# A change to a kernel

A Trainium2 kernel in raw Bass. Each change is traced through the code before it is run; then its result is given, and at the end why.

## The inputs

From the reference program:

~~~python
kernel_name = 'mk_xattn_ffn_d2_seqx_r4_30d0ad'
~~~

The reference program's inputs, by name, type and shape:

~~~text
x: float32 [4, 1024, 256]
ctx_768: float32 [4, 77, 192]
L0_xattn_Wq: float32 [256, 1024]
L0_xattn_Wk: float32 [192, 1024]
L0_xattn_Wv: float32 [192, 1024]
L0_xattn_Wo: float32 [1024, 256]
L0_xattn_bo: float32 [256]
L0_ffn_gate_w: float32 [8, 256]
L0_ffn_W1: float32 [8, 384, 256]
L0_ffn_W2: float32 [8, 256, 192]
L0_ffn_Ws1: float32 [768, 256]
L0_ffn_Ws2: float32 [256, 384]
L1_xattn_Wq: float32 [256, 256]
L1_xattn_bq: float32 [256]
L1_xattn_Wk: float32 [192, 256]
L1_xattn_bk: float32 [256]
L1_xattn_Wv: float32 [192, 256]
L1_xattn_bv: float32 [256]
L1_xattn_Wo: float32 [256, 256]
L1_xattn_bo: float32 [256]
L1_xattn_ln_gamma: float32 [256]
L1_xattn_ln_beta: float32 [256]
L1_ffn_weight: float32 [256, 256]
L1_ffn_bias: float32 [256]
~~~

## The kernel

This version passes the check below. Parts that the changes do not touch are left out, as marked.

~~~python
from contextlib import ExitStack
import concourse.bass as bass
from concourse import mybir
ALU = mybir.AluOpType
ACT = mybir.ActivationFunctionType
AX_X = mybir.AxisListType.X
F32 = mybir.dt.float32
F32R = mybir.dt.float32r
BF16 = mybir.dt.bfloat16
I32 = mybir.dt.int32
ds = bass.ds
P = 128
D = 256
DC = D // P
B, N = 4, 1024
T = B * N
TB = 512
TJ = TB // P
NBLK = T // TB
# ... lines 20 to 29 left out
def layer_norm_stats(dve, x_tile, stats, mean_var, ready_sem):
    for j in range(TJ):
        dve.bn_stats(stats[:, j, :], x_tile(j))
    dve.drain()
    for j in range(TJ):
        last = dve.bn_aggr(mean_var[:, j, :], stats[:, j, :])
    last.then_inc(ready_sem, 1)
def inverse_std(gp, g, rstd, var, eps_sem, eps_count, ready_sem):
    gp.tensor_tensor(rstd[:, :], var, g["eps"][:, :], ALU.add).then_inc(eps_sem, 1)
    gp.wait_ge(eps_sem, eps_count)
    gp.tensor_tensor(rstd[:, :], rstd[:, :], g["minus_half"][:, :], ALU.pow).then_inc(ready_sem, 1)
# ... lines 41 to 56 left out
def attention0_weights(nc, g, w, ctx):
    sb = lambda name, shape, dt: ctx.enter_context(nc.sbuf_tensor(name, shape, dt))
# ... lines 59 to 65 left out
    with ExitStack() as tmp:
        t = lambda name, shape, dt: tmp.enter_context(nc.sbuf_tensor(name, shape, dt))
        sem = lambda name: tmp.enter_context(nc.semaphore(name))
# ... lines 69 to 84 left out
        with nc.Block() as block:
            @block.sync
            def _(sp):
                sp.dma_start(ctxs[:, :, :], w["ctx_768"].rearrange("b k c -> k b c")).then_inc(ctx_in, 16)
                for dst, src, s in ((wks, w["L0_xattn_Wk"], wk_in), (wvs, w["L0_xattn_Wv"], wv_in)):
                    sp.dma_start(dst[:, :, :], src.rearrange("(c p) n -> p c n", p=CP)).then_inc(s, 16)
                sp.dma_start(wqs[:, :, :], w["L0_xattn_Wq"].rearrange("(c p) n -> p c n", p=P)).then_inc(wq_in, 16)
                sp.dma_start(wos[:, :, :], w["L0_xattn_Wo"].rearrange("(c p) n -> p c n", p=P)).then_inc(wo_in, 16)
                sp.dma_start(g["bo0"][:, :], w["L0_xattn_bo"].partition_broadcast(P)).then_inc(bo_in, 16)
                sp.dma_start(g["x"][:, :, :, :], w["x"].rearrange("b (n p j) d -> p (b n) j d", p=P, j=TJ)).then_inc(x_in, 16)
                sp.wait_ge(bo_in, 16)
                sp.wait_ge(x_in, 16)
            @block.gpsimd
            def _(gp):
                gp.memset(g["ident"][:, :], 0.0).then_inc(ident_zero, 1)
                gp.wait_ge(ident_zero, 1)
                gp.affine_select(out=g["ident"][:, :], in_=g["ident"][:, :], compare_op=ALU.not_equal, fill=1.0,
                                 base=0, pattern=[[-1, P]], channel_multiplier=1).then_inc(ident_done, 1)
                gp.memset(g["minus_half"][:, :], -0.5)
                gp.memset(g["half"][:, :], 0.5)
                gp.memset(g["eps"][:, :], LN_EPS)
                for i in range(2):
                    gp.memset(f32(g["kbd"][i][:, :, :]), 0.0)
                    gp.memset(f32(g["vz"][i][:, :]), 0.0)
            @block.scalar
            def _(act):
# ... lines 111 to 117 left out
                for u in range(2, K_USE):
                    act.wait_ge(bank_mm, u + 1)
                    act.activation(g["wqT"][0][:, 2 * (u - 2):2 * (u - 1), :], bank[u][:, :].rearrange("p (a d) -> p a d", a=2),
                                   ACT.Copy, scale=DH0 ** -0.5).then_inc(bank_hi, 1)
# ... lines 122 to 127 left out
            def _(dve):
# ... lines 129 to 136 left out
                for u in range(2, K_USE):
                    dve.wait_ge(bank_hi, u + 1)
                    pair2 = slice(2 * (u - 2), 2 * (u - 1))
                    dve.scalar_tensor_tensor(g["wqT"][1][:, pair2, :], bank[u][:, :].rearrange("p (a d) -> p a d", a=2),
                                             DH0 ** -0.5, f32(g["wqT"][0][:, pair2, :]), ALU.mult, ALU.subtract).then_inc(bank_lo, 1)
# ... lines 142 to 186 left out
def attention0(nc, g):
    with ExitStack() as ctx:
        sb = lambda name, shape, dt: ctx.enter_context(nc.sbuf_tensor(name, shape, dt))
        sem = lambda name: ctx.enter_context(nc.semaphore(name))
# ... lines 191 to 194 left out
        stats, mean_var, rstd = sb("stats0", [P, TJ, 6], F32), sb("mean_var0", [P, TJ, 2], F32), sb("rstd0", [P, TJ], F32)
# ... lines 196 to 231 left out
        def x_tile(b, blk):
            return lambda j: g["x"][:, ds(b * BPB + blk, 1), j, :].rearrange("p a d -> p (a d)")
        with nc.Block() as block:
            @block.gpsimd
            def _(gp):
                def normalize(b, t):
                    for k in range(NB):
                        gp.wait_ge(inv_ready, b * TB_BANKS + t * NB + k + 1)
                        pr = probs_of(t, k)
                        gp.tensor_tensor(pr, pr, row_inv[t % 2][:, heads(k)].unsqueeze(2).to_broadcast([P, BANK_HEADS[k], KEYS]),
                                         ALU.mult).then_inc(prob_ready, 1)
                def block_rstd(b, blk):
                    gp.wait_ge(mv_ready, b * BPB + blk + 1)
# ... lines 245 to 257 left out
                def batch(b, nxt):
# ... lines 259 to 269 left out
            def _(act):
                def diagonals(b, kind):
                    for half in range(2):
                        r, *dst = diagonal(0, half)
                        act.activation(dst[kind], (g["kT"], g["vT"])[kind][r, :, ds(b * KEYS, KEYS)], ACT.Copy).then_inc(bd_hi, 1)
# ... lines 275 to 284 left out
                def exps(b, t, k):
# ... lines 286 to 290 left out
                    for n, h in enumerate(range(BANK_HEAD0[k], BANK_HEAD0[k] + BANK_HEADS[k])):
                        last = act.activation(prob[t % 2][:, h * KEYS:(h + 1) * KEYS],
                                              score[t % 2][k][:, n * KEYS:(n + 1) * KEYS], ACT.Exp,
                                              bias=neg_max[t % 2][:, h:h + 1])
# ... lines 295 to 326 left out
                def batch(b, nxt):
# ... lines 328 to 347 left out
            def _(dve):
# ... lines 349 to 357 left out
                def norm_of(b, blk):
                    dve.wait_ge(rstd_ready, b * BPB + blk + 1)
# ... lines 360 to 371 left out
                def maxima(b, t, k):
                    dve.wait_ge(score_mm, b * TB_BANKS + t * NB + k + 1)
                    dve.tensor_reduce(neg_max[t % 2][:, heads(k)], scores_of(t, k), AX_X, ALU.max, negate=True).then_inc(max_ready, 1)
                def sums(b, t):
                    for k in range(NB):
                        dve.wait_ge(exp_done, b * TB_BANKS + t * NB + k + 1)
                        dve.tensor_reduce(row_sum[:, heads(k)], probs_of(t, k), AX_X, ALU.add).then_inc(sum_done, 1)
# ... lines 379 to 392 left out
                def add_out(b, t):
# ... lines 394 to 397 left out
                    dve.tensor_tensor(x_tile(b, blk)(j), acc[:, 0:D], x_tile(b, blk)(j), ALU.add).then_inc(out_added, 1)
# ... lines 399 to 422 left out
                def batch(b, nxt):
# ... lines 424 to 456 left out
            def _(pe):
# ... lines 458 to 538 left out
                def batch(b, nxt):
# ... lines 540 to 569 left out
def experts_weights(nc, g, w, ctx):
    sb = lambda name, shape, dt: ctx.enter_context(nc.sbuf_tensor(name, shape, dt))
# ... lines 572 to 574 left out
    g["before"] = sb("before", [P, E, E], F32)
    with ExitStack() as tmp:
        t = lambda name, shape, dt: tmp.enter_context(nc.sbuf_tensor(name, shape, dt))
        sem = lambda name: tmp.enter_context(nc.semaphore(name))
# ... lines 579 to 581 left out
        bank = [tmp.enter_context(nc.psum_tensor(f"w1_bank{i}", [P, 512], F32)) for i in range(8)]
# ... lines 583 to 598 left out
        with nc.Block() as block:
# ... lines 600 to 616 left out
            def _(gp):
                gp.memset(g["before"][:, :, :], 1.0).then_inc(ones_done, 1)
                gp.wait_ge(ones_done, 1)
                gp.affine_select(out=g["before"][:, :, :], in_=g["before"][:, :, :], compare_op=ALU.is_gt, fill=0.0,
                                 base=0, pattern=[[1, E], [-1, E]], channel_multiplier=0)
# ... lines 622 to 644 left out
            def _(act):
                for n, use in enumerate(uses):
                    src, hi = moved(use, n, 0)
                    act.wait_ge(bank_mm, n + 1)
                    act.activation(hi, src, ACT.Copy).then_inc(bank_hi, 1)
            @block.vector
            def _(dve):
                for n, use in enumerate(uses):
                    src, hi = moved(use, n, 0)
                    _, lo = moved(use, n, 1)
                    dve.wait_ge(bank_hi, n + 1)
                    dve.tensor_tensor(lo, src, f32(hi), ALU.subtract).then_inc(bank_lo, 1)
def experts(nc, g, scratch):
    with ExitStack() as ctx:
        sb = lambda name, shape, dt: ctx.enter_context(nc.sbuf_tensor(name, shape, dt))
        pb = lambda name: ctx.enter_context(nc.psum_tensor(name, [P, 512], F32))
        xn = sb("xn1", [P, TJ, D], F32)
        xnT = [[sb(f"xnT1_{s}_{i}", [P, DC, TB], F32R) for i in range(2)] for s in range(2)]
        stats, mean_var, rstd = sb("stats1", [P, TJ, 6], F32), sb("mean_var1", [P, TJ, 2], F32), sb("rstd1", [P, TJ], F32)
# ... lines 664 to 672 left out
        py, pg = [pb(f"py{s}") for s in range(2)], [pb(f"pg{s}") for s in range(2)]
        acc = [pb(f"acc1_{s}") for s in range(2)]
        tr, pgate = pb("tr1"), pb("pgate")
        names = ("mv_ready", "eps_done", "rstd_ready", "xn_ready", "tr_mm", "tr_hi", "tr_lo", "gate_mm", "gmax_done", "logit_ready",
# ... lines 677 to 679 left out
        s = {n: ctx.enter_context(nc.semaphore(n + "1")) for n in names}
# ... lines 681 to 724 left out
        def pe_block(pe, n, par, nxt):
            for c in range(HCH):
                if c + 2 < HCH:
                    pe_up(pe, n, par, c + 2)
                elif nxt:
                    pe_up(pe, n + 1, 1 - par, c + 2 - HCH)
                pe_down(pe, n, c)
                if nxt and c in PE_STEPS:
                    pe_next(pe, n + 1, 1 - par, PE_STEPS.index(c))
# ... lines 734 to 747 left out
        def act_block(act, n, par, nxt):
            for c in range(HCH):
                if c + 1 < HCH:
                    act_silu(act, n, par, c + 1)
                elif nxt:
                    act_silu(act, n + 1, 1 - par, 0)
                act.wait_ge(s["hid_done"], HCH * n + c + 1)
                act.activation(hidT[c % 3][0][:, :], hid[c % 3][:, :], ACT.Copy).then_inc(s["hid_hi"], 1)
                if nxt and c in ACT_STEPS:
                    act_next(act, n + 1, 1 - par, ACT_STEPS.index(c))
        def gp_next(gp, n):
            gp.wait_ge(s["mv_ready"], n + 1)
            inverse_std(gp, g, rstd, mean_var[:, :, 1], s["eps_done"], n + 1, s["rstd_ready"])
        def gp_block(gp, n, par, nxt):
            if nxt:
                gp_next(gp, n + 1)
            gp.wait_ge(s["w_all_in"], 4 * 16 * (n + 1))
            for c in range(SHARED, HCH):
                gp.wait_ge(s["silu_done"], HCH * n + c + 1)
                bank = (HCH * par + c) % 2
                gp.tensor_tensor(gated[bank][:, :], gated[bank][:, :], weight_all[:, c - SHARED, :], ALU.mult).then_inc(s["silu_weighted"], 1)
        def x_tile(n):
            return lambda j: g["x"][:, ds(n, 1), j, :].rearrange("p a d -> p (a d)")
        def dve_next(dve, n, par, part):
            if part == 0:
                layer_norm_stats(dve, x_tile(n), stats, mean_var, s["mv_ready"])
            elif part == 1:
                dve.wait_ge(s["rstd_ready"], n + 1)
                for j in range(TJ):
                    last = dve.tensor_scalar(xn[:, j, :], x_tile(n)(j), mean_var[:, j, 0:1], rstd[:, j:j + 1], ALU.subtract, ALU.mult)
# ... lines 778 to 782 left out
            elif part == 2 + DC:
                dve.wait_ge(s["gate_mm"], 2 * (n + 1))
                logits = pgate[:, 0:TJ * E].rearrange("p (j e) -> p j e", e=E)
                dve.tensor_reduce(gmax[:, :], logits, AX_X, ALU.max).then_inc(s["gmax_done"], 1)
# ... lines 787 to 789 left out
            else:
                dve.wait_ge(s["expv_ready"], n + 1)
                dve.tensor_reduce(gsum[:, :], expv[:, :, :], AX_X, ALU.add).then_inc(s["gsum_done"], 1)
# ... lines 793 to 795 left out
                dve.tensor_tensor(route[:, :, :], expv[:, :, :], ginv[:, :].unsqueeze(2).to_broadcast([P, TJ, E]),
                                  ALU.mult).then_inc(s["route_done"], 1)
# ... lines 798 to 803 left out
                dve.tensor_tensor(tie[:, :, :, :], tie[:, :, :, :], g["before"][:, :, :].unsqueeze(1).to_broadcast([P, TJ, E, E]),
                                  ALU.mult).then_inc(s["tied_done"], 1)
# ... lines 806 to 808 left out
                dve.tensor_reduce(rank[:, :, :], above[:, :, :, :], AX_X, ALU.add).then_inc(s["rank_done"], 1)
                dve.wait_ge(s["rank_done"], n + 1)
                dve.scalar_tensor_tensor(weight[:, :, :], rank[:, :, :], float(TOP_K), route[:, :, :], ALU.is_lt, ALU.mult).then_inc(s["weight_ready"], 1)
        def dve_hidden(dve, n, par, c):
# ... lines 813 to 817 left out
            dve.tensor_tensor(hid[c % 3][:, :], py[bank][:, :], gated[bank][:, :], ALU.mult).then_inc(s["hid_done"], 1)
        def dve_block(dve, n, par, nxt):
# ... lines 820 to 829 left out
            for a in range(2):
                xa = g["x"][:, ds(n, 1), 2 * a:2 * a + 2, :].rearrange("p a j d -> p (a j d)")
                last = dve.tensor_tensor(xa, acc[a][:, :], xa, ALU.add)
            last.then_inc(s["acc_free"], 1)
        def sp_next(sp, n, first):
# ... lines 835 to 841 left out
            for dst, e in ((weight_all[:, 0:ROUTED:3, :], 0), (weight_all[0:half, 1:ROUTED:3, :], 0),
                           (weight_all[half:P, 1:ROUTED:3, :], 1), (weight_all[:, 2:ROUTED:3, :], 1)):
                sp.dma_start(dst, row[e].partition_broadcast(dst.shape[0])).then_inc(s["w_all_in"], 16)
        LOOPS = NBLK // 2 - 1
        with nc.Block() as block:
            @block.sync
            def _(sp):
                sp_next(sp, 0, True)
                with sp.Fori(0, LOOPS) as it:
                    for a in range(2):
                        sp_next(sp, 2 * it + a + 1, False)
                sp_next(sp, NBLK - 1, False)
            @block.gpsimd
            def _(gp):
                gp_next(gp, 0)
                with gp.Fori(0, LOOPS) as it:
                    for a in range(2):
                        gp_block(gp, 2 * it + a, a, True)
                gp_block(gp, NBLK - 2, 0, True)
                gp_block(gp, NBLK - 1, 1, False)
            @block.scalar
            def _(act):
                for part in range(len(ACT_STEPS)):
                    act_next(act, 0, 0, part)
                act_silu(act, 0, 0, 0)
                with act.Fori(0, LOOPS) as it:
                    for a in range(2):
                        act_block(act, 2 * it + a, a, True)
                act_block(act, NBLK - 2, 0, True)
                act_block(act, NBLK - 1, 1, False)
            @block.vector
            def _(dve):
                dve.sem_inc(s["acc_free"], 1)
                dve.sem_inc(s["tr_lo"], 1)
                dve.sem_inc(s["wT_ready"], 1)
                for part in range(len(DVE_STEPS)):
                    dve_next(dve, 0, 0, part)
                dve_hidden(dve, 0, 0, 0)
                with dve.Fori(0, LOOPS) as it:
                    for a in range(2):
                        dve_block(dve, 2 * it + a, a, True)
                dve_block(dve, NBLK - 2, 0, True)
                dve_block(dve, NBLK - 1, 1, False)
            @block.tensor
            def _(pe):
                for part in range(len(PE_STEPS)):
                    pe_next(pe, 0, 0, part)
                for c in range(2):
                    pe_up(pe, 0, 0, c)
                with pe.Fori(0, LOOPS) as it:
                    for a in range(2):
                        pe_block(pe, 2 * it + a, a, True)
                pe_block(pe, NBLK - 2, 0, True)
                pe_block(pe, NBLK - 1, 1, False)
# ... lines 896 to 906 left out
def attention1_weights(nc, g, w, ctx):
    sb = lambda name, shape, dt: ctx.enter_context(nc.sbuf_tensor(name, shape, dt))
# ... lines 909 to 911 left out
    g["vbd"] = [sb(f"vbd{i}", [P, B, DC, C3, CMAX, SLOT], F32R) for i in range(2)]
    g["head_rows"] = sb("head_rows", [P, HH, KEYS], F32)
    g["bq1"], g["bo1"], g["gamma"], g["beta"] = (sb(n, [P, D], F32) for n in ("bq1", "bo1", "gamma", "beta"))
    with ExitStack() as tmp:
        t = lambda name, shape, dt: tmp.enter_context(nc.sbuf_tensor(name, shape, dt))
        sem = lambda name: tmp.enter_context(nc.semaphore(name + "3w"))
        ctxs = t("ctxs1", [KEYS, B, CTX], F32)
# ... lines 919 to 923 left out
        k, ksq, v = (t(n, [KEYS, B, D], F32) for n in ("k1", "k1sq", "v1"))
        vh = [t(f"v1_{i}", [KEYS, B, D], F32R) for i in range(2)]
        knorm, kinv = t("knorm", [KEYS, B], F32), t("kinv", [KEYS, B], F32)
# ... lines 927 to 929 left out
        bank = [tmp.enter_context(nc.psum_tensor(f"w3_bank{i}", [P, 512], F32)) for i in range(8)]
# ... lines 931 to 935 left out
        SPREAD = [(b, c) for b in range(B) for c in range(C3)]
# ... lines 937 to 942 left out
        with nc.Block() as block:
            @block.sync
            def _(sp):
                sp.dma_start(ctxs[:, :, :], w["ctx_768"].rearrange("b k c -> k b c")).then_inc(ctx_in, 16)
                for dst, src, p, s in ((wks, w["L1_xattn_Wk"], CP, wk_in), (wvs, w["L1_xattn_Wv"], CP, wv_in),
                                       (wqs, w["L1_xattn_Wq"], P, wq_in), (wos, w["L1_xattn_Wo"], P, wo_in)):
                    sp.dma_start(dst[:, :, :], src.rearrange("(c p) n -> p c n", p=p)).then_inc(s, 16)
                for dst, src in ((bk, w["L1_xattn_bk"]), (bv, w["L1_xattn_bv"])):
                    sp.dma_start(dst[:, :], src.partition_broadcast(P)).then_inc(bias_in, 16)
                rows = ((g["bq1"], w["L1_xattn_bq"]), (g["bo1"], w["L1_xattn_bo"]), (g["gamma"], w["L1_xattn_ln_gamma"]), (g["beta"], w["L1_xattn_ln_beta"]))
                for dst, src in rows:
                    sp.dma_start(dst[:, :], src.partition_broadcast(P)).then_inc(row_in, 16)
                sp.wait_ge(row_in, 16 * len(rows))
            @block.gpsimd
            def _(gp):
                gp.memset(g["head_rows"][:, :, :], 1.0).then_inc(fill, 1)
                gp.memset(row_head[:, :, :], 1.0).then_inc(fill, 1)
                gp.memset(spread_f[:, HALF:], 0.0).then_inc(fill, 1)
                gp.memset(spread_f[:, 0:HALF], 1.0).then_inc(fill, 1)
                n = ones_where(gp, g["head_rows"][:, :, :], ((0, 1, [[-DH3, HH], [0, KEYS]]), (DH3 - 1, -1, [[DH3, HH], [0, KEYS]])), 0)
                n = ones_where(gp, row_head[:, :, :], ((0, 1, [[P, C3], [-KEYS, HH]]), (KEYS - 1, -1, [[-P, C3], [KEYS, HH]])), n)
                n = ones_where(gp, spread_f[:, 0:HALF], ((0, 1, [[0, HH], [-1, KEYS]]), (0, -1, [[0, HH], [1, KEYS]])), n)
                for i in range(2):
                    gp.memset(f32(g["vbd"][i][:, :, :, :, :, :]), 0.0).then_inc(v_zero, 1)
                gp.wait_ge(norm_out, 1)
                gp.tensor_tensor(knorm[:, :], knorm[:, :], g["half"][0:KEYS, 0:B], ALU.pow).then_inc(norm_pow, 1)
# ... lines 969 to 984 left out
            def _(dve):
# ... lines 986 to 993 left out
                for n, (dst, bias, s) in enumerate(((k, bk, k_out), (k, bk, k_out), (v, bv, v_out), (v, bv, v_out))):
                    dve.wait_ge(mm, 2 + n + 1)
                    a = n % 2
                    dve.tensor_tensor(dst[:, 2 * a:2 * a + 2, :], bank[2 + n][0:KEYS, :].rearrange("p (b d) -> p b d", d=D), two(bias),
                                      ALU.add).then_inc(s, 1)
                dve.wait_ge(k_out, 2)
                dve.tensor_tensor(ksq[:, :, :], k[:, :, :], k[:, :, :], ALU.mult).then_inc(sq_out, 1)
                dve.wait_ge(sq_out, 1)
                dve.tensor_reduce(knorm[:, :], ksq[:, :, :], AX_X, ALU.add).then_inc(norm_out, 1)
# ... lines 1003 to 1007 left out
                dve.tensor_tensor(k[:, :, :], k[:, :, :], kinv[:, :].unsqueeze(2).to_broadcast([KEYS, B, D]), ALU.mult).then_inc(kn_out, 1)
# ... lines 1009 to 1015 left out
                for c, (h0, h1) in enumerate(C3_HEADS):
                    dve.tensor_copy(g["vbd"][0][:, :, :, c, 0:h1 - h0, DH3],
                                    row_head[:, c, h0:h1].unsqueeze(1).unsqueeze(1).to_broadcast([P, B, DC, h1 - h0]))
                for n, (b, c) in enumerate(SPREAD):
                    h0, h1 = C3_HEADS[c]
                    dve.wait_ge(mm, 8 + n + 1)
                    for i in range(2):
                        src = bank[n % 8][:, i * D:(i + 1) * D].rearrange("p (f h d) -> p f h d", f=DC, d=DH3)[:, :, h0:h1, :]
                        keep = row_head[:, c, h0:h1].unsqueeze(1).unsqueeze(3).to_broadcast([P, DC, h1 - h0, DH3])
                        last = dve.tensor_tensor(g["vbd"][i][:, b, :, c, 0:h1 - h0, 0:DH3], src, keep, ALU.mult)
                    last.then_inc(vbd_out, 1)
            @block.tensor
            def _(pe):
                pe.wait_ge(ctx_in, 16)
                for c in range(CC):
                    for b in range(B):
# ... lines 1032 to 1044 left out
                for f in range(DC):
                    for b in range(B):
# ... lines 1047 to 1057 left out
def attention1(nc, g):
    with ExitStack() as ctx:
        sb = lambda name, shape, dt: ctx.enter_context(nc.sbuf_tensor(name, shape, dt))
        pb = lambda name: ctx.enter_context(nc.psum_tensor(name, [P, 512], F32))
        kbd = [sb(f"kbd1_{i}", [P, DC, HH, KEYS], F32R) for i in range(2)]
        xn = sb("xn3", [P, TJ, D], F32)
# ... lines 1064 to 1069 stand in the diff
        qT = [[sb(f"qT{s}_{i}", [P, DC, TB], F32R) for i in range(2)] for s in range(2)]
        prob = [sb(f"prob3_{s}", [P, TB], F32) for s in range(PROB_BUFFERS)]
        probT = [[sb(f"probT3_{s}_{i}", [P, TB], F32R) for i in range(2)] for s in range(PROB_BUFFERS)]
        sums, o = sb("sums3", [P, TJ, H3], F32), sb("o3", [P, TJ, D], F32)
        oT = [sb(f"oT{i}", [P, DC, TB], F32R) for i in range(2)]
        y = sb("y3", [P, TJ, D], F32)
        score = [pb(f"score3_{s}") for s in range(2)]
        acc = [pb(f"acc3_{j}") for j in range(TJ)]
# ... lines 1078 to 1084 stand in the diff
        pair = lambda tile, a: tile[:, 2 * a:2 * a + 2, :]
        banked = lambda bank: bank[:, :].rearrange("p (j d) -> p j d", d=D)
        def is_block(n, *blocks):
            return isinstance(n, int) and n in blocks
        def tr_use(n, kind, dc):
            if kind == 0:
                return (0 if is_block(n, 0) else 6 * n - 2) + dc
            if kind == 1:
                return (2 if is_block(n, 0) else 6 * n) + dc
            return 6 * n + (4 if is_block(n, NBLK - 1) else 8) + dc
        def proj_use(n, kind, a):
            if kind == 0:
                return (0 if is_block(n, 0) else 4 * n - 2) + a
            return 4 * n + (2 if is_block(n, NBLK - 1) else 4) + a
# ... lines 1099 to 1103 left out
        def x_tile(n):
            return lambda j: g["x"][:, ds(n, 1), j, :].rearrange("p a d -> p (a d)")
        def x_block(n):
            return g["x"][:, ds(n, 1), :, :].rearrange("p a j d -> p (a j) d")
        def pe_transpose(pe, n, kind, dc, src):
            use = tr_use(n, kind, dc)
            if not is_block(use, 0):
# ... lines 1111 to 1114 left out
        def pe_project(pe, n, kind, a, xT, weight):
            use = proj_use(n, kind, a)
            if not is_block(use, 0):
# ... lines 1118 to 1138 left out
        def pe_back(pe, n, part):
            if part < 2:
                if part == 0:
                    pe.wait_ge(s["o_ready"], n + 2)
# ... lines 1143 to 1145 left out
        def pe_scores(pe, n, par, batch, c):
            f, cc, rows = chunk(c)
            if cc == 0:
                pe.wait_ge(s["kbd_ready"], DC * batch + f + 1)
                pe.wait_ge(s["tr_lo"], tr_use(n, 1, f) + 1)
            if c >= 2 or not is_block(n, 0):
# ... lines 1152 to 1156 left out
        def pe_values(pe, n, par, batch, c):
# ... lines 1158 to 1160 left out
            if c == 0:
                pe.wait_ge(s["o_ready"], n + 1)
            for j in range(TJ):
                out = acc[j][:, (f * HH + h0) * SLOT:(f * HH + h1) * SLOT]
                for q, (i, k) in enumerate(HI_LO_PASSES):
                    v = g["vbd"][k][0:rows, ds(batch, 1), f, cc, 0:h1 - h0, :].rearrange("p a h d -> p (a h d)")
                    last = pe.matmul(out, probT[slot(par, c)][i][0:rows, j * P:(j + 1) * P], v, start=(c == 0 and q == 0),
                                     stop=(c == NC3 - 1 and q == 2), skip_group_check=True)
# ... lines 1169 to 1175 stand in the diff
                elif nxt and c + 1 == NC3:
                    pe_scores(pe, n + 1, 1 - par, next_batch, 0)
                pe_values(pe, n, par, batch, c)
                if nxt and c + 1 == NC3:
                    pe_scores(pe, n + 1, 1 - par, next_batch, 1)
                if prv and c in PE_BACK:
                    pe_back(pe, n - 1, PE_BACK[c])
                if nxt and c in PE_FRONT:
                    pe_front(pe, n + 1, PE_FRONT[c])
# ... lines 1185 to 1192 left out
        def act_exp(act, n, par, c):
            rows = chunk(c)[2]
            act.wait_ge(s["score_mm"], NC3 * n + c + 1)
            if c >= PROB_BUFFERS or not is_block(n, 0):
                act.wait_ge(s["prob_lo"], NC3 * n + c - PROB_BUFFERS + 1)
            act.activation(prob[slot(par, c)][0:rows, :], score[c % 2][0:rows, :], ACT.Exp, scale=DH3 ** -0.5).then_inc(s["exp_done"], 1)
        def act_hi(act, n, par, c):
            rows = chunk(c)[2]
            act.wait_ge(s["exp_done"], NC3 * n + c + 1)
# ... lines 1202 to 1208 stand in the diff
                act_hi(act, n, par, c)
                if prv and c in (1, 2):
                    act_split(act, n - 1, 2, c - 1, oT)
                if nxt and c in (3, 4):
                    act_split(act, n + 1, 0, c - 3, xnT)
                if nxt and c == 6:
# ... lines 1215 to 1222 stand in the diff
        def dve_stats(dve, n):
            layer_norm_stats(dve, x_tile(n), stats, mean_var, s["mv_ready"])
        def dve_normalize(dve, n):
            dve.wait_ge(s["rstd_ready"], n + 1)
            for j in range(TJ):
                last = dve.tensor_scalar(xn[:, j, :], x_tile(n)(j), mean_var[:, j, 0:1], rstd[:, j:j + 1], ALU.subtract, ALU.mult)
# ... lines 1229 to 1232 left out
        def dve_unit_queries(dve, n, par):
# ... lines 1234 to 1238 left out
            for j in range(TJ):
                last = dve.tensor_scalar(qn[:, j, :], qp[par][:, j, :], qinv[:, j:j + 1], None, ALU.mult)
            last.then_inc(s["qn_ready"], 1)
        def dve_keys(dve, batch, f):
            for i in range(2):
                keys = f32(g["k1T"][i][:, f, ds(batch * KEYS, KEYS)]).unsqueeze(1).to_broadcast([P, HH, KEYS])
                last = dve.tensor_tensor(kbd[i][:, f, :, :], keys, g["head_rows"][:, :, :], ALU.mult)
            last.then_inc(s["kbd_ready"], 1)
        def dve_outputs(dve, n):
# ... lines 1248 to 1251 left out
            last.then_inc(s["sums_done"], 1)
            dve.wait_ge(s["sums_done"], n + 1)
            for j in range(TJ):
                last = dve.tensor_tensor(o[:, j, :].rearrange("p (h d) -> p h d", d=DH3), slots[j][:, :, 0:DH3],
                                         sums[:, j, :].unsqueeze(2).to_broadcast([P, H3, DH3]), ALU.mult)
            last.then_inc(s["o_ready"], 1)
# ... lines 1258 to 1262 left out
        def dve_y_stats(dve, n):
            dve.wait_ge(s["proj_out"], proj_use(n, 1, 1) + 1)
            layer_norm_stats(dve, lambda j: y[:, j, :], y_stats, y_mean_var, s["y_mv"])
        def dve_gamma(dve, n):
            dve.wait_ge(s["y_rstd"], n + 1)
            for j in range(TJ):
                last = dve.scalar_tensor_tensor(y[:, j, :], y[:, j, :], y_mean_var[:, j, 0:1], g["gamma"][:, :], ALU.subtract, ALU.mult)
            last.then_inc(s["y_gamma"], 1)
        def dve_update(dve, n):
            dve.wait_ge(s["y_gamma"], n + 1)
# ... lines 1273 to 1279 stand in the diff
                rows = chunk(c)[2]
                dve.wait_ge(s["prob_hi"], NC3 * n + c + 1)
                dve.tensor_tensor(probT[slot(par, c)][1][0:rows, :], prob[slot(par, c)][0:rows, :], f32(probT[slot(par, c)][0][0:rows, :]),
                                  ALU.subtract).then_inc(s["prob_lo"], 1)
                if c == 0 and par == 0:
                    dve_keys(dve, batch, 1)
                if nxt and c == 0:
                    dve_stats(dve, n + 1)
                if prv and c in (1, 2):
# ... lines 1289 to 1294 stand in the diff
                    dve_residual(dve, n - 1, 1 - par, c - 3)
                if nxt and c in (5, 6):
                    dve_queries(dve, n + 1, 1 - par, c - 5)
                if nxt and par == 1 and c == 7:
                    dve_keys(dve, next_batch, 0)
                if prv and c == 5:
                    dve_y_stats(dve, n - 1)
                if prv and c == 6:
                    dve_gamma(dve, n - 1)
                if nxt and c == 7:
                    dve_unit_queries(dve, n + 1, 1 - par)
                if nxt and c in (8, 9):
# ... lines 1307 to 1312 stand in the diff
        def gp_root(gp, n):
            gp.wait_ge(s["ssq_done"], n + 1)
# ... lines 1315 to 1317 left out
        def gp_beta(gp, n):
            gp.wait_ge(s["xn_ready"], n + 1)
            gp.tensor_tensor(x_block(n), x_block(n), four_tiles(g["beta"]), ALU.add).then_inc(s["beta_added"], 1)
# ... lines 1321 to 1342 stand in the diff
                gp_ln(gp, 0)
                gp_root(gp, 0)
# ... lines 1345 to 1351 stand in the diff
                    act_split(act, 0, 0, dc, xnT)
                act_squares(act, 0, 0)
                for dc in range(DC):
                    act_split(act, 0, 1, dc, qT[0])
                act_exp(act, 0, 0, 0)
# ... lines 1357 to 1362 stand in the diff
                dve_stats(dve, 0)
                dve_keys(dve, 0, 0)
# ... lines 1365 to 1371 left out
                    dve_split(dve, 0, 1, dc, qT[0])
                each_block(dve, dve_block)
# ... lines 1374 to 1384 stand in the diff
                    pe_front(pe, 0, part)
                for c in range(2):
                    pe_scores(pe, 0, 0, 0, c)
                each_block(pe, pe_block)
                for part in range(4):
                    pe_back(pe, NBLK - 1, part)
# ... lines 1391 to 1396 left out
def quantize_step(dve, step, q, e, v, scale):
    if step == 0:
        return dve.tensor_scalar(q, v, scale, FP8_MAX, ALU.mult, ALU.min)
    if step == 1:
        return dve.tensor_scalar(e.bitcast(I32), q.bitcast(I32), EXPONENT_BITS, None, ALU.bitwise_and)
    if step == 2:
        return dve.tensor_scalar(e, e, FP8_MIN_NORMAL, ROUND_AT, ALU.max, ALU.mult)
# ... lines 1404 to 1460 stand in the diff
        pb = lambda name: ctx.enter_context(nc.psum_tensor(name, [P, 512], F32))
        ws, we, wq = (sb(n, [P, DC, D], F32) for n in ("ffn_ws", "ffn_we", "ffn_wq"))
        wqT = sb("ffn_wqT", [P, DC, D], BF16)
        bias = sb("ffn_bias", [P, D], F32)
# ... lines 1465 to 1473 left out
        names = ("w_in", "bias_in", "amax_done", "small_mm", "limit_done", "wq_step", "wq_mm",
                 "wqT_out", "q_step", "q_ready", "tr_mm", "qT_out", "mm", "z_out", "x_done", "stored")
        s = {n: ctx.enter_context(nc.semaphore(n + "4")) for n in names}
        with nc.Block() as block:
            @block.sync
            def _(sp):
                sp.dma_start(ws[:, :, :], w["L1_ffn_weight"].rearrange("(c p) d -> p c d", p=P)).then_inc(s["w_in"], 16)
                sp.dma_start(bias[:, :], w["L1_ffn_bias"].partition_broadcast(P)).then_inc(s["bias_in"], 16)
                out_blocks = out.rearrange("b (n p j) d -> p (b n) j d", p=P, j=TJ)
                for n in range(NBLK):
                    sp.wait_ge(s["x_done"], n + 1)
                    sp.dma_start(out_blocks[:, n, :, :], g["x"][:, n, :, :]).then_inc(s["stored"], 16)
                sp.wait_ge(s["stored"], 16 * NBLK)
            @block.vector
            def _(dve):
                dve.tensor_reduce(amax[:, 0:1], g["xf_max"][:, :], AX_X, ALU.max)
                dve.wait_ge(s["w_in"], 16)
                dve.tensor_reduce(amax[:, 1:2], ws[:, :, :].rearrange("p c d -> p (c d)"), AX_X, ALU.max,
                                  apply_absolute_value=True).then_inc(s["amax_done"], 1)
                dve.wait_ge(s["small_mm"], 1)
                dve.tensor_reduce(limit[:, 0:1], small[0:2, 0:P], AX_X, ALU.max).then_inc(s["limit_done"], 1)
# ... lines 1495 to 1499 left out
                dve.tensor_scalar(limit[:, 0:1], limit[:, 0:1], FP8_MAX, FP8_MAX, ALU.mult, ALU.min).then_inc(s["limit_done"], 1)
# ... lines 1501 to 1507 left out
                dve.tensor_tensor(dequant[:, :], scales[:, 2:3], scales[:, 3:4], ALU.mult)
# ... lines 1509 to 1513 left out
                dve.sem_inc(s["q_step"], 1)
                def quantize(n, par, first):
                    xf = g["xf"][:, ds(n, 1), :, :].rearrange("p a j d -> p (a j) d")
                    for step in range(QUANT_STEPS):
# ... lines 1518 to 1521 left out
                        last = quantize_step(dve, step, q[par][:, :, :], e[:, :, :], xf, scales[:, 0:1])
                        last.then_inc(s["q_step"], 1)
                def finish(n, par):
                    for a in range(2):
                        dve.wait_ge(s["mm"], 2 * n + a + 1)
                        for b in range(2):
                            j = 2 * a + b
                            last = dve.scalar_tensor_tensor(z[par][:, j, :], acc[2 * par + a][:, b * D:(b + 1) * D], dequant[:, 0:1], bias[:, :],
                                                            ALU.mult, ALU.add)
                        last.then_inc(s["z_out"], 1)
                for n in range(NBLK + 1):
                    if n < NBLK:
                        quantize(n, n % 2, n == 0)
                    if n >= 1:
                        if n >= 3:
                            dve.wait_ge(s["x_done"], n - 2)
                        finish(n - 1, (n - 1) % 2)
            @block.gpsimd
            def _(gp):
                for n in range(NBLK):
                    gp.wait_ge(s["z_out"], 2 * n + 2)
                    gp.tensor_tensor(g["x"][:, n, :, :], g["x"][:, n, :, :], z[n % 2][:, :, :], ALU.add).then_inc(s["x_done"], 1)
            @block.scalar
            def _(act):
                for c in range(DC):
                    act.wait_ge(s["wq_mm"], c + 1)
                    act.activation(wqT[:, c, :], tr[c][:, 0:D], ACT.Copy).then_inc(s["wqT_out"], 1)
                for n in range(NBLK):
                    if n >= 2:
                        act.wait_ge(s["mm"], 2 * n - 2)
                    for dc in range(DC):
                        act.wait_ge(s["tr_mm"], DC * n + dc + 1)
                        act.activation(qT[n % 2][:, dc, :], tr[dc][:, :], ACT.Copy).then_inc(s["qT_out"], 1)
# ... lines 1555 to 1593 left out
def program(nc, w, out):
    with ExitStack() as ctx:
        g = {}
        sb = lambda name, shape, dt: ctx.enter_context(nc.sbuf_tensor(name, shape, dt))
# ... lines 1598 to 1602 left out
        with ExitStack() as weights0:
            attention0_weights(nc, g, w, weights0)
            attention0(nc, g)
        weight_rows = nc.dram_tensor("weight_rows", (E, TB), F32, kind="Internal").ap()
# ... lines 1607 to 1618 stand in the diff
          'L1_xattn_Wv', 'L1_xattn_bv', 'L1_xattn_Wo', 'L1_xattn_bo', 'L1_xattn_ln_gamma', 'L1_xattn_ln_beta',
          'L1_ffn_weight', 'L1_ffn_bias']
def kernel(**inputs):
# ... lines 1622 to 1626 left out
    for name in INPUTS:
        a = np.ascontiguousarray(inputs[name])
        arrays["in_" + name] = a
        views[name] = nc.dram_tensor("in_" + name, a.shape, mybir.dt.from_np(a.dtype), kind="ExternalInput").ap()
    out = nc.dram_tensor("out", (B, N, D), F32, kind="ExternalOutput").ap()
# ... lines 1632 to 1634 left out
~~~

## The check

Each version is built for the chip and then run in the instruction-level simulator with its race detector on. The run must end, and the outputs must be finite and agree with the reference within bounds. A version can fail by a data race, a semaphore race, a deadlock, NaN or inf, wrong values, a read of memory that it has not written, or a refusal by the build. The simulator fills memory that was never written with NaN and refuses most reads of bytes that still belong to an earlier tile. The race detector takes semaphore waits and drains, with what follows from them, as order. Queue order serves between TensorE's matmuls and transposes, except in the row-tile case below; on another engine it does not order a compute instruction's write after an earlier compute instruction's read, whatever the distance. It also counts as data races, when nothing orders them, two engines on one PSUM bank and 32-partition quadrant, reads included; two matmuls from different row tiles of one tiling mode into one bank and quadrant; and two Pool instructions in which different Q7 cores both read or both write the same 16 partitions, the cores being counted from each operand's start partition. A wait on an engine's compute instruction covers its earlier compute instructions. Most reads of SBUF or PSUM bytes last written under another tensor's name are refused, padding included.

## Change 1, to the kernel above

~~~diff
--- before.py
+++ after.py
@@ -1064,6 +1064,8 @@
         xnT = [sb(f"xnT3_{i}", [P, DC, TB], F32R) for i in range(2)]
         stats, mean_var, rstd = sb("stats3", [P, TJ, 6], F32), sb("mean_var3", [P, TJ, 2], F32), sb("rstd3", [P, TJ], F32)
         y_stats, y_mean_var, y_rstd = sb("stats_y", [P, TJ, 6], F32), sb("mean_var_y", [P, TJ, 2], F32), sb("rstd_y", [P, TJ], F32)
+        f_stats, f_mean_var = sb("stats_f", [P, TJ, 6], F32), sb("mean_var_f", [P, TJ, 2], F32)
+        f_rstd, f_shift = sb("rstd_f", [P, TJ], F32), sb("shift_f", [P, TJ], F32)
         qp, qres = [sb(f"qp{s}", [P, TJ, D], F32) for s in range(2)], [sb(f"qres{s}", [P, TJ, D], F32) for s in range(2)]
         qn, sq = sb("qn", [P, TJ, D], F32), sb("sq", [P, TJ, D], F32)
         qnorm, qinv = sb("qnorm", [P, TJ], F32), sb("qinv", [P, TJ], F32)
@@ -1078,7 +1080,8 @@
         tr, proj = pb("tr3"), pb("proj3")
         names = ("mv_ready", "eps_done", "rstd_ready", "xn_ready", "tr_mm", "tr_hi", "tr_lo", "proj_mm", "proj_out", "ssq_done", "root_done",
                  "norm_done", "qinv_done", "qn_ready", "qres_ready", "kbd_ready", "score_mm", "exp_done", "prob_hi", "prob_lo", "pv_mm",
-                 "sums_done", "o_ready", "y_mv", "y_eps", "y_rstd", "y_gamma", "beta_added")
+                 "sums_done", "o_ready", "y_mv", "y_eps", "y_rstd", "y_gamma", "beta_added",
+                 "f_mv", "f_eps", "f_rstd", "f_shift", "f_seen", "f_ready", "x_done")
         s = {n: ctx.enter_context(nc.semaphore(n + "3")) for n in names}
         two_tiles = lambda ap: ap[:, :].unsqueeze(1).to_broadcast([P, 2, D])
         four_tiles = lambda ap: ap[:, :].unsqueeze(1).to_broadcast([P, TJ, D])
@@ -1169,7 +1172,7 @@
             last.then_inc(s["pv_mm"], 1)
         PE_FRONT = {2: 0, 3: 1, 4: 2, 5: 3, 7: 4, 8: 5}
         PE_BACK = {0: 0, 1: 1, 2: 2, 3: 3}
-        def pe_block(pe, n, par, batch, next_batch, prv, nxt):
+        def pe_block(pe, n, par, batch, next_batch, prv, nxt, prv2):
             for c in range(NC3):
                 if c + 2 < NC3:
                     pe_scores(pe, n, par, batch, c + 2)
@@ -1202,7 +1205,7 @@
             if c >= PROB_BUFFERS or not is_block(n, 0):
                 act.wait_ge(s["pv_mm"], NC3 * n + c - PROB_BUFFERS + 1)
             act.activation(probT[slot(par, c)][0][0:rows, :], prob[slot(par, c)][0:rows, :], ACT.Copy).then_inc(s["prob_hi"], 1)
-        def act_block(act, n, par, batch, next_batch, prv, nxt):
+        def act_block(act, n, par, batch, next_batch, prv, nxt, prv2):
             for c in range(NC3):
                 if c + 1 < NC3:
                     act_exp(act, n, par, c + 1)
@@ -1215,8 +1218,17 @@
                     act_squares(act, n + 1, 1 - par)
                 if nxt and c in (8, 9):
                     act_split(act, n + 1, 1, c - 8, qT[1 - par])
+                if prv2 and c == 4:
+                    act_last_norm(act, n - 2)
             if nxt:
                 act_exp(act, n + 1, 1 - par, 0)
+        def act_last_norm(act, n):
+            act.wait_ge(s["f_shift"], n + 1)
+            act.sem_inc(s["f_seen"], 1)
+            for j in range(TJ):
+                last = act.activation(g["xf"][:, ds(n, 1), j, :].rearrange("p a d -> p (a d)"), x_tile(n)(j), ACT.Identity,
+                                      scale=f_rstd[:, j:j + 1], bias=f_shift[:, j:j + 1])
+            last.then_inc(s["f_ready"], 1)
         def dve_split(dve, n, kind, dc, dst):
             dve.wait_ge(s["tr_hi"], tr_use(n, kind, dc) + 1)
             dve.tensor_tensor(dst[1][:, dc, :], tr[:, :], f32(dst[0][:, dc, :]), ALU.subtract).then_inc(s["tr_lo"], 1)
@@ -1273,7 +1285,9 @@
             dve.wait_ge(s["beta_added"], n + 1)
             for j in range(TJ):
                 last = dve.scalar_tensor_tensor(x_tile(n)(j), y[:, j, :], y_rstd[:, j:j + 1], x_tile(n)(j), ALU.mult, ALU.add)
-        def dve_block(dve, n, par, batch, next_batch, prv, nxt):
+            if is_block(n, NBLK - 1):
+                last.then_inc(s["x_done"], 1)
+        def dve_block(dve, n, par, batch, next_batch, prv, nxt, prv2):
             if prv:
                 dve_outputs(dve, n - 1)
             for c in range(NC3):
@@ -1289,6 +1303,10 @@
                     dve_split(dve, n - 1, 2, c - 1, oT)
                 if nxt and c == 1:
                     dve_normalize(dve, n + 1)
+                if prv2 and c == 2:
+                    dve_last_stats(dve, n - 2)
+                if prv2 and c == 3:
+                    dve_last_shift(dve, n - 2)
                 if nxt and c in (3, 4):
                     dve_split(dve, n + 1, 0, c - 3, xnT)
                 if prv and c in (3, 4):
@@ -1307,6 +1325,17 @@
                     dve_split(dve, n + 1, 1, c - 8, qT[1 - par])
                 if prv and c == 8:
                     dve_update(dve, n - 1)
+                if prv2 and c == 9:
+                    dve_last_max(dve, n - 2)
+        def dve_last_stats(dve, n):
+            layer_norm_stats(dve, x_tile(n), f_stats, f_mean_var, s["f_mv"])
+        def dve_last_shift(dve, n):
+            dve.wait_ge(s["f_rstd"], n + 1)
+            dve.scalar_tensor_tensor(f_shift[:, :], f_mean_var[:, :, 0], -1.0, f_rstd[:, :], ALU.mult, ALU.mult).then_inc(s["f_shift"], 1)
+        def dve_last_max(dve, n):
+            dve.wait_ge(s["f_ready"], n + 1)
+            dve.tensor_reduce(g["xf_max"][:, ds(n, 1)], g["xf"][:, ds(n, 1), :, :].rearrange("p a j d -> p a (j d)"), AX_X, ALU.max,
+                              apply_absolute_value=True)
         def gp_ln(gp, n):
             gp.wait_ge(s["mv_ready"], n + 1)
             inverse_std(gp, g, rstd, mean_var[:, :, 1], s["eps_done"], n + 1, s["rstd_ready"])
@@ -1321,22 +1350,30 @@
         def gp_y(gp, n):
             gp.wait_ge(s["y_mv"], n + 1)
             inverse_std(gp, g, y_rstd, y_mean_var[:, :, 1], s["y_eps"], n + 1, s["y_rstd"])
-        def gp_block(gp, n, par, batch, next_batch, prv, nxt):
+        def gp_last_rstd(gp, n):
+            gp.wait_ge(s["f_mv"], n + 1)
+            inverse_std(gp, g, f_rstd, f_mean_var[:, :, 1], s["f_eps"], n + 1, s["f_rstd"])
+        def gp_block(gp, n, par, batch, next_batch, prv, nxt, prv2):
             if nxt:
                 gp_ln(gp, n + 1)
             if prv:
                 gp_beta(gp, n - 1)
+            if prv2:
+                gp_last_rstd(gp, n - 2)
+            if prv:
                 gp_y(gp, n - 1)
             if nxt:
                 gp_root(gp, n + 1)
                 gp_residual(gp, n + 1, 1 - par)
-        LOOPS = NBLK // 2 - 1
+        LOOPS = (NBLK - 4) // 2
         def each_block(eng, body):
-            body(eng, 0, 0, 0, 0, False, True)
+            body(eng, 0, 0, 0, 0, False, True, False)
+            body(eng, 1, 1, 0, 1, True, True, False)
+            body(eng, 2, 0, 1, 1, True, True, True)
             with eng.Fori(0, LOOPS) as it:
-                body(eng, 2 * it + 1, 1, it, it + 1, True, True)
-                body(eng, 2 * it + 2, 0, it + 1, it + 1, True, True)
-            body(eng, NBLK - 1, 1, B - 1, B - 1, True, False)
+                body(eng, 2 * it + 3, 1, it + 1, it + 2, True, True, True)
+                body(eng, 2 * it + 4, 0, it + 2, it + 2, True, True, True)
+            body(eng, NBLK - 1, 1, B - 1, B - 1, True, False, True)
         with nc.Block() as block:
             @block.gpsimd
             def _(gp):
@@ -1345,7 +1382,10 @@
                 gp_residual(gp, 0, 0)
                 each_block(gp, gp_block)
                 gp_beta(gp, NBLK - 1)
+                gp_last_rstd(gp, NBLK - 2)
                 gp_y(gp, NBLK - 1)
+                gp.wait_ge(s["f_ready"], NBLK - 1)
+                gp_last_rstd(gp, NBLK - 1)
             @block.scalar
             def _(act):
                 for dc in range(DC):
@@ -1357,6 +1397,8 @@
                 each_block(act, act_block)
                 for dc in range(DC):
                     act_split(act, NBLK - 1, 2, dc, oT)
+                for n in (NBLK - 2, NBLK - 1):
+                    act_last_norm(act, n)
             @block.vector
             def _(dve):
                 dve.sem_inc(s["o_ready"], 1)
@@ -1374,11 +1416,18 @@
                 dve_outputs(dve, NBLK - 1)
                 for dc in range(DC):
                     dve_split(dve, NBLK - 1, 2, dc, oT)
+                dve_last_stats(dve, NBLK - 2)
+                dve_last_shift(dve, NBLK - 2)
                 for a in range(2):
                     dve_residual(dve, NBLK - 1, 1, a)
                 dve_y_stats(dve, NBLK - 1)
                 dve_gamma(dve, NBLK - 1)
                 dve_update(dve, NBLK - 1)
+                dve.wait_ge(s["x_done"], 1)
+                dve_last_stats(dve, NBLK - 1)
+                dve_last_shift(dve, NBLK - 1)
+                for n in (NBLK - 2, NBLK - 1):
+                    dve_last_max(dve, n)
             @block.tensor
             def _(pe):
                 for part in range(6):
@@ -1404,57 +1453,6 @@
     if step == 3:
         return dve.scalar_tensor_tensor(q, q, -FP8_MAX, e, ALU.max, ALU.add)
     return dve.tensor_tensor(q, q, e, ALU.subtract)
-def last_layer_norm(nc, g):
-    with ExitStack() as ctx:
-        sb = lambda name, shape, dt: ctx.enter_context(nc.sbuf_tensor(name, shape, dt))
-        stats = sb("stats5", [P, TJ, 6], F32)
-        mean_var, rstd, shift = ([sb(f"{n}5_{s}", shape, F32) for s in range(2)]
-                                 for n, shape in (("mean_var", [P, TJ, 2]), ("rstd", [P, TJ]), ("shift", [P, TJ])))
-        names = ("mv_ready", "eps_done", "rstd_ready", "shift_ready", "shift_seen", "xf_ready")
-        s = {n: ctx.enter_context(nc.semaphore(n + "5")) for n in names}
-        def x_tile(n):
-            return lambda j: g["x"][:, ds(n, 1), j, :].rearrange("p a d -> p (a d)")
-        def dve_stats(dve, n, par):
-            layer_norm_stats(dve, x_tile(n), stats, mean_var[par], s["mv_ready"])
-        def dve_shift(dve, n, par):
-            dve.wait_ge(s["rstd_ready"], n + 1)
-            dve.scalar_tensor_tensor(shift[par][:, :], mean_var[par][:, :, 0], -1.0, rstd[par][:, :], ALU.mult, ALU.mult).then_inc(s["shift_ready"], 1)
-        def dve_max(dve, n):
-            dve.wait_ge(s["xf_ready"], n + 1)
-            dve.tensor_reduce(g["xf_max"][:, ds(n, 1)], g["xf"][:, ds(n, 1), :, :].rearrange("p a j d -> p a (j d)"), AX_X, ALU.max,
-                              apply_absolute_value=True)
-        with nc.Block() as block:
-            @block.gpsimd
-            def _(gp):
-                with gp.Fori(0, NBLK // 2) as it:
-                    for a in range(2):
-                        n = 2 * it + a
-                        gp.wait_ge(s["mv_ready"], n + 1)
-                        inverse_std(gp, g, rstd[a], mean_var[a][:, :, 1], s["eps_done"], n + 1, s["rstd_ready"])
-            @block.scalar
-            def _(act):
-                with act.Fori(0, NBLK // 2) as it:
-                    for a in range(2):
-                        n = 2 * it + a
-                        act.wait_ge(s["shift_ready"], n + 1)
-                        act.sem_inc(s["shift_seen"], 1)
-                        for j in range(TJ):
-                            last = act.activation(g["xf"][:, ds(n, 1), j, :].rearrange("p a d -> p (a d)"), x_tile(n)(j), ACT.Identity,
-                                                  scale=rstd[a][:, j:j + 1], bias=shift[a][:, j:j + 1])
-                        last.then_inc(s["xf_ready"], 1)
-            @block.vector
-            def _(dve):
-                dve_stats(dve, 0, 0)
-                def body(n, par, nxt):
-                    dve_shift(dve, n, par)
-                    if nxt:
-                        dve_stats(dve, n + 1, 1 - par)
-                    dve_max(dve, n)
-                with dve.Fori(0, NBLK // 2 - 1) as it:
-                    for a in range(2):
-                        body(2 * it + a, a, True)
-                body(NBLK - 2, 0, True)
-                body(NBLK - 1, 1, False)
 def quantized_ffn(nc, g, w, out):
     with ExitStack() as ctx:
         sb = lambda name, shape, dt: ctx.enter_context(nc.sbuf_tensor(name, shape, dt))
@@ -1607,12 +1605,11 @@
         with ExitStack() as weights1:
             experts_weights(nc, g, w, weights1)
             experts(nc, g, weight_rows)
+        g["xf"] = sb("xf", [P, NBLK, TJ, D], F32)
+        g["xf_max"] = sb("xf_max", [P, NBLK], F32)
         with ExitStack() as weights3:
             attention1_weights(nc, g, w, weights3)
             attention1(nc, g)
-        g["xf"] = sb("xf", [P, NBLK, TJ, D], F32)
-        g["xf_max"] = sb("xf_max", [P, NBLK], F32)
-        last_layer_norm(nc, g)
         quantized_ffn(nc, g, w, out)
 INPUTS = ['x', 'ctx_768', 'L0_xattn_Wq', 'L0_xattn_Wk', 'L0_xattn_Wv', 'L0_xattn_Wo', 'L0_xattn_bo', 'L0_ffn_gate_w',
           'L0_ffn_W1', 'L0_ffn_W2', 'L0_ffn_Ws1', 'L0_ffn_Ws2', 'L1_xattn_Wq', 'L1_xattn_bq', 'L1_xattn_Wk', 'L1_xattn_bk',
~~~

### Trace

1. Hunks in order.
- Tiles `f_stats` [P,4,6], `f_mean_var` [P,4,2], `f_rstd` and `f_shift` [P,4] are added, one copy each (160 B per partition).
- Seven semaphores are added: `f_mv`, `f_eps`, `f_rstd`, `f_shift`, `f_seen`, `f_ready`, `x_done`, each with suffix 3.
- `pe_block`, `act_block`, `dve_block` and `gp_block` take `prv2`.
- ACT gains `act_last_norm(n - 2)` at c == 4, DVE gains stats at c == 2, shift at c == 3 and max at c == 9, and Pool gains `gp_last_rstd(n - 2)` between beta and y.
- `dve_update` of the last block raises `x_done`.
- `each_block` peels blocks 0, 1, 2 and the last, with `LOOPS = (NBLK - 4) // 2`.
- Tails on Pool, ACT and DVE handle blocks NBLK-2 and NBLK-1.
- `last_layer_norm` and its Block go. `xf` and `xf_max` are allocated before `attention1_weights`.

2. Block schedule. T = 4096 and TB = 512, so NBLK = 8 and LOOPS = 2. Peeled blocks are 0, 1, 2. it=0 gives 3 and 4, it=1 gives 5 and 6, then 7. Batches should be n // 2. Block 1: 0, next 1. Block 2: 1, next 1. Block 3: `it + 1` = 1, next 2. Block 4: 2, 2. Block 5: 2, next 3. Block 6: 3, 3. Block 7: 3. Parities are 0,1,0,1,0,1,0,1. All eight are right.

3. Do literal ints 1 and 2 upset `is_block`? It tests only for 0 or NBLK-1 on block numbers, and `tr_use(1, 0, 0)` = 6 - 2 = 4, the same as the loop expression gave. `n - 1` = 0 from block 1 was an int-free value before, and gives `tr_use(0, 2, 0)` = 8 either way. `is_block(use, 0)` is not newly true, since these uses are nonzero. `proj_use(0, 1, 0)` = 4, also nonzero.

4. Coverage of `xf`. Blocks 2..7 with `prv2` handle n - 2 = 0..5, and the tails handle 6 and 7. All eight columns of `xf_max` and all of `xf` are written, under their own names, before `quantized_ffn` reads them in a later Block.

5. Does `dve_last_stats(n - 2)` see the final x? `dve_update(n - 1)` runs at c == 8 of block n, so x of block k is written in block k+1 and read in block k+2 at c == 2. Both are DVE, and the Trainium skill's Vector page warns that the pipeline drain does not make a same-engine read after write safe. In blocks 2..6, `dve_stats(n + 1)` at c == 0 contains `dve.drain()` between the two. Block 7 has nxt False, so that drain is absent. There `dve_outputs(6)` opens the block with `last.then_inc(s["sums_done"], 1)` and `dve.wait_ge(s["sums_done"], n + 1)`; that wait covers every earlier DVE instruction, update(5) included. The tail's `dve_outputs(NBLK - 1)` does the same for update(6). Update(7) has `x_done` and `dve.wait_ge(s["x_done"], 1)`, value 1 from one increment only.

6. Single-buffered `f_rstd`: can Pool overwrite it while ACT reads it as `scale`? Within the blocks, Pool's write for k+1 follows `f_mv` >= k+2. DVE raises that after `dve_last_max(k)`, which waited `f_ready` >= k+1, after ACT's four activations of k. For 6, max(5) at c == 9 of block 7 precedes `dve_last_stats(6)`. For 7 the tail's max(6) comes too late to help, but Pool has `gp.wait_ge(s["f_ready"], NBLK - 1)`, value 7, which is ACT's increment for block 6. The shift's read of `f_rstd` lies before `f_shift`, hence before `f_ready`.

7. `f_shift` overwritten by DVE: shift(k+1) waits `f_rstd` >= k+2. In blocks the preceding max(k) already waited for ACT. In the tail, shift(7) waits `f_rstd` >= 8, raised only after Pool saw `f_ready` >= 7. ACT's reads for 6 are complete.

8. `f_mean_var` and `f_stats`. Pool's variance read of k is covered by the `f_rstd` wait in shift(k). DVE's own mean read in shift(k) is a write-after-read candidate against bn_aggr(k+1); `dve.drain()` stands before the aggregation. For `f_stats`, bn_aggr(k) raised `f_mv`, Pool waited, and DVE waited `f_rstd`, before bn_stats(k+1). bn_stats to bn_aggr inside one call has the drain. The pow on Pool waits `f_eps` >= n+1.

9. With the removed Block gone, the stats stand inside `attention1`'s Block and no longer after its end-of-Block ordering, which gave x complete before stats. Step 5 replaces that. The removed Block's inner waits mv, rstd, shift and xf reappear as `f_mv`, `f_rstd`, `f_shift`, `f_ready`.

10. Deadlock in a middle block, n = 4. DVE at c == 1 waits for `rstd_ready`, from Pool's first job. At c == 2 it raises `f_mv` = 3; at c == 3 it waits `f_rstd` >= 3. Pool does ln(5), beta(3) on an earlier `xn_ready`, then last_rstd(2), before `gp_y(3)` which needs c == 5. Had y come first there would be a cycle; it does not. ACT waits `f_shift` >= 3 after its c == 4 work, while DVE's c == 3 shift needs only ACT's hi copies through 3 and splits of c <= 2. DVE at c == 9 waits `f_ready` >= 3, from ACT's c == 4. Nothing circular.

11. Tail. DVE: outputs(7), splits, stats(6) with `f_mv` = 7, shift(6). Pool: beta(7), last_rstd(6), then y(7) after DVE's y stats. ACT: splits, norm(6), `f_ready` = 7. Pool passes 7 and waits `f_mv` >= 8. DVE updates 7, passes `x_done`, raises `f_mv` = 8, shift(7), ACT norm(7), max(6), max(7). It ends.

12. Semaphore counts: each new semaphore has one incrementing engine and thresholds rising by one. `f_ready` may be 8 when DVE waits for 7; one engine's ordered increments satisfy it. `f_seen` has no waiter.

13. Operands: Identity activation with [P,1] scale and bias in SBUF, as the removed code had. No new PSUM operand, and Pool touches SBUF only.

14. Space. `xf` is 8·4·256·4 = 32768 B, now live through `attention1_weights` and `attention1` together with x (another 32768 B). SLOT, KEYS, PROB_BUFFERS and several tiles are in left-out lines, so the total cannot be formed. The printed attention1 tiles alone are of the order of 90 KiB, plus weights. This remains the open risk.

15. Weighing. No race, cycle, stale read or missing block shows in the printed lines. The riskiest new access is Pool's write of the single `f_rstd` for block 7 while ACT may still scale block 6; `gp.wait_ge(s["f_ready"], NBLK - 1)` closes it. A refusal for space is the next likeliest result. The forecast is a pass.

Verdict before the run: it passes the check (chance of passing: 77 in 100).

### Result

The version passed the check.

## Why change 1 passed

A near version failed with a data race:

~~~text
RaceCondition: Single-core race (core 0)
WRITE(rstd_f) without proper synchronization with prior op READ(rstd_f) which is Activation instruction #1273, but this WRITE is only synchronized with Activation instructions through #1272.
Prior Instruction I-8096 : ACT Activation out=[dt.float32@xf_set+6144:[[8192, 128], [1, 256]]] in=[dt.float32@x_res_set+6144:[[8192, 128], [1, 256]], dt.float32@shift_f_set:[[4, 128], [1, 1]], dt.float32@rstd_f_set:[[4, 128], [1, 1]], 0] func=ActivationFunctionType.Identity 
[cut]
~~~

From that version to this one:

~~~diff
--- before.py
+++ after.py
@@ -1385,4 +1385,5 @@
                 gp_last_rstd(gp, NBLK - 2)
                 gp_y(gp, NBLK - 1)
+                gp.wait_ge(s["f_ready"], NBLK - 1)
                 gp_last_rstd(gp, NBLK - 1)
             @block.scalar
~~~

The easiest place to break is the single copy of `f_rstd`. The removed code had `rstd` and `mean_var` twice, by parity.

In the blocks, DVE's `dve_last_max(k)` waits `f_ready` before `dve_last_stats(k+1)` raises `f_mv`, so Pool's next write follows ACT's reads. The DVE tail breaks that chain: stats and shift of block 7 come before the max of block 6. `f_mv` = 8 therefore says nothing of ACT's scaling of block 6. Pool's `gp.wait_ge(s["f_ready"], NBLK - 1)` supplies the order: `f_ready` reaches 7 on the last of block 6's four activations.

The near version lacks only that line. Its message names a READ of `rstd_f` by ACT writing `xf` at offset 6144 = 6 · 1024 elements, which is block 6, j = 0, with the WRITE ordered only through the ACT instruction before it. The writer is cut; likely it is the Pool add that opens `inverse_std` for block 7. The same wait also guards `f_shift`, since DVE's shift of block 7 waits for `f_rstd` = 8.

The rule, from the check and the message: a write after another engine's read needs a wait that covers that read.

On a chip. No chip run of this version is shown, and a pass in the simulator leaves that open.

The trace in hindsight. The forecast was right. Step 6 decided it: it found that max(6) comes too late and closed the gap with Pool's wait for 7, which the near run confirms. Step 7 rightly derives the `f_shift` order from the same wait. The recounts of steps 2, 3, 10 and 11 hold: NBLK 8, LOOPS 2, `tr_use` 4 and 8, beta and `gp_last_rstd` before `gp_y`.

Step 14's "of the order of 90 KiB" rests on a guess: the printed tiles with known shapes give about 68 KiB, plus 6 KiB for each of the PROB_BUFFERS slots, with `kbd` unknown. The pass settles that space doubt for the build, and shows no deadlock in the block order of step 10.

To carry over. When a double-buffered statistic becomes a single tile inside a software pipeline, check the tail on its own: where a consumer wait moves after the next producer step, the write needs a wait that covers the last reader, the writer's own or another engine's that the writer has waited behind, as DVE's write of `f_shift` does through Pool's.
